# A change to a kernel

A Trainium2 kernel in raw Bass. Each change is traced through the code before it is run; then its result is given, and at the end why.

## The inputs

From the reference program:

~~~python
kernel_name = 'mk_adaln_ffn_d1_seqx_r4_936328'
_drawn_inputs = setup_inputs
def setup_inputs(seed: int=0):
    np.random.seed(seed)
    _w = jnp.asarray
    def _rec_inputs():
        import jax
        import jax.numpy as jnp
        _rk = jax.random.key(seed)
        x = -1.394e-06 + 0.9999 * jax.random.normal(jax.random.fold_in(_rk, 1), (16, 256, 512), jnp.float32)
        _lenS = 256 - jax.random.randint(jax.random.fold_in(_rk, 7), (16,), 0, max(1, 256 // 4) + 1, jnp.int32)
        _lenS2 = 256 - jax.random.randint(jax.random.fold_in(_rk, 8), (16,), 0, max(1, 256 // 4) + 1, jnp.int32)
        cond_2048 = -0.00499425 + 1.0058 * jax.random.normal(jax.random.fold_in(_rk, 11), (16, 512), jnp.float32)
        return (x, cond_2048)
    x, cond_2048 = _rec_inputs()
    def _L0_cond_setup():
        import jax, jax.numpy as jnp
        import numpy as np
        B, T, D = (16, 128, 512)
        key = jax.random.key(seed)
        k0, k1, k2, k3 = jax.random.split(key, 4)
        scale = 1.0 / np.sqrt(D)
        return {'initial_state': jax.random.normal(k0, (B, D), jnp.float32), 'inputs': jax.random.normal(k1, (B, T, D), jnp.float32), 'W_ih': jax.random.normal(k2, (D, 3 * D), jnp.float32) * scale, 'W_hh': jax.random.normal(k3, (D, 3 * D), jnp.float32) * scale, 'b_ih': jnp.zeros((3 * D,), jnp.float32), 'b_hh': jnp.zeros((3 * D,), jnp.float32)}
    _L0_cond_all = _L0_cond_setup()
    _L0_cond_in = {k: v for k, v in _L0_cond_all.items() if k in ('W_ih', 'W_hh', 'b_ih', 'b_hh')}
    del _L0_cond_all
    def _L0_ffn_setup():
        import jax, jax.numpy as jnp
        import numpy as np
        TOP_K = 2
        key = jax.random.key(seed)
        ks = jax.random.split(key, 5)
        B, T, D, E, H = (4, 512, 512, 8, 352)
        s = 1.0 / np.sqrt(D)
        sh = 1.0 / np.sqrt(H)
        return {'x': jax.random.normal(ks[0], (B, T, D), dtype=jnp.float32), 'Wg': jax.random.normal(ks[1], (E, D), dtype=jnp.float32) * s, 'W1': jax.random.normal(ks[2], (E, H, D), dtype=jnp.float32) * s, 'W2': jax.random.normal(ks[3], (E, H, D), dtype=jnp.float32) * s, 'W3': jax.random.normal(ks[4], (E, D, H), dtype=jnp.float32) * sh}
    _L0_ffn_all = _L0_ffn_setup()
    _L0_ffn_in = {k: v for k, v in _L0_ffn_all.items() if k in ('Wg', 'W1', 'W2', 'W3')}
    del _L0_ffn_all
    return {'x': x, 'cond_2048': cond_2048, 'L0_cond_W_ih': _L0_cond_in['W_ih'], 'L0_cond_W_hh': _L0_cond_in['W_hh'], 'L0_cond_b_ih': _L0_cond_in['b_ih'], 'L0_cond_b_hh': _L0_cond_in['b_hh'], 'L0_ffn_Wg': _L0_ffn_in['Wg'], 'L0_ffn_W1': _L0_ffn_in['W1'], 'L0_ffn_W2': _L0_ffn_in['W2'], 'L0_ffn_W3': _L0_ffn_in['W3']}
def setup_inputs(seed=0):
    import zlib
    import numpy as np
    out = dict(_drawn_inputs(seed))
    spreads = {'L0_cond_b_ih': (0.0, 0.1), 'L0_cond_b_hh': (0.0, 0.323)}
    factors = {'cond_2048': 3.616}
    for name, (base, spread) in spreads.items():
        noise = np.random.default_rng([zlib.crc32(name.encode()), seed]).standard_normal(out[name].shape)
        drawn = base * np.exp(spread * noise) if base else spread * noise
        out[name] = jnp.asarray(drawn.astype(out[name].dtype))
    for name, factor in factors.items():
        out[name] = (out[name] * factor).astype(out[name].dtype)
    return out
~~~

## The kernel

This version passes the check below. Parts that the changes do not touch are left out, as marked.

~~~python
from contextlib import ExitStack
import concourse.bass as bass
from concourse import mybir
F32 = mybir.dt.float32
F32R = mybir.dt.float32r
F16 = mybir.dt.float16
I32 = mybir.dt.int32
U32 = mybir.dt.uint32
ALU = mybir.AluOpType
ACT = mybir.ActivationFunctionType
AX_X = mybir.AxisListType.X
RMAX = bass.bass_isa.ReduceOp.max
P = 128
def gru_moe_kernel(nc, x_feat, x_tok, h0_feat, w_hh, b_feat, w_gate, w_units, w_inproj, out):
    CHUNKS, _, K, CHUNK_TOK = x_feat.shape
    B = h0_feat.shape[2]
    D = K * P
    M = 3 * K
    E = w_gate.shape[2]
    UNITS = w_units.shape[0]
    HE = UNITS * P // E
    WI = w_inproj.shape[0]
    MW = M // WI
    NTOK = CHUNKS * CHUNK_TOK
    T = NTOK // B
    BS = 4
    BTOK = BS * B
    UNITS_X = NTOK // P
    GS = P // B
    GROUPS = NTOK // P
    CAP = NTOK
    SLOTS = CAP // P
    DUMMY = E * SLOTS
    TILES = (2 * NTOK + E * (P - 1)) // P
    FULL = -((E * (P - 1) - 2 * NTOK) // P)
    NOBODY = 1 << 20
# ... lines 37 to 51 stand in the diff
        return (j + 7) // 2 if j < FULL else GROUPS
    BLOCKS = T // BS
    BATCH = M // 2
    def batch_at(t):
# ... lines 56 to 66 stand in the diff
        if (t + 1 - FIRST) % CYCLE == 0 and t + 1 >= FIRST:
            work += [("X", (t + 1 - FIRST) // CYCLE)]
        return work
    main = [b for t in range(T) for b in blocks(t)]
    LAST = GROUPS - 1
    tail = [("R1", LAST)]
    for j in range(MAIN_TILES, TILES + 2):
# ... lines 74 to 80 stand in the diff
            tail += [("B", j)]
        if j == MAIN_TILES:
            tail += [("R2", LAST)]
        if j - 1 < TILES:
            tail += [("T", j - 1)]
    TR_NO = {b: n for n, b in enumerate([b for b in main + tail if b[0] in ("T", "R1")
                                              or b[0] == "X" and b[1] <= MAIN_TILES])}
# ... lines 88 to 90 left out
    for b in main + tail:
# ... lines 92 to 117 left out
    with ExitStack() as ctx:
        def sb(name, shape, dt=F32):
            return ctx.enter_context(nc.sbuf_tensor(name, shape, dt))
        def ps(name, shape, dt=F32):
            return ctx.enter_context(nc.psum_tensor(name, shape, dt))
        def sem(name):
            return ctx.enter_context(nc.semaphore(name))
        ident = sb("ident", [P, P], F16)
        earlier = sb("earlier", [P, P], F16)
        ones = sb("ones", [P, P], F16)
# ... lines 128 to 137 left out
        mags = sb("mags", [P, 12])
# ... lines 139 to 156 left out
        xgt = sb("xgt", [P, 4 * D], F16)
# ... lines 158 to 163 left out
        WORK = 4 * D
        work = sb("work", [P, WORK // 4 + 2 * HE + HB * P])
# ... lines 166 to 190 left out
        top = sb("top", [P, 8])
# ... lines 192 to 200 left out
        pos_i = sb("pos_i", [P, 2], I32)
# ... lines 202 to 210 left out
        fold = sb("fold", [P, E])
        taken = sb("taken", [P, 1])
        next_v = sb("next_v", [P, E])
# ... lines 214 to 220 stand in the diff
        tsc = sb("tsc", [P, 4, 4])
        wi_sum = sb("wi_sum", [P, WI])
        wi_max_sb = sb("wi_max_sb", [P, WI])
        wi_pw = sb("wi_pw", [P, WI])
# ... lines 225 to 230 stand in the diff
        h_tok = nc.dram_tensor("h_tok", [NTOK, 2 * D], F16, kind="Internal").ap()
        meta = nc.dram_tensor("meta", [(DUMMY + 1) * P, 2], F32, kind="Internal").ap()
        gr_ps = ps("gr_ps", [P, K, 2, B])
# ... lines 234 to 238 left out
        gi_ps = ps("gi_ps", [P, 512])
        y_ps = ps("y_ps", [P, 512])
        tr_ps = ps("tr_ps", [P, 1024], F16)
        BATCH_BANKS = (gi_ps, b_ps)
        def route_ps(g):
            return a_ps if g < LAST else gi_ps
        small_loaded = sem("small_loaded")
# ... lines 246 to 252 stand in the diff
        consts = sem("consts")
        setup = sem("setup")
        whh_mag = sem("whh_mag")
        mags_summed = sem("mags_summed")
        max_ready = sem("max_ready")
        wi_mag = sem("wi_mag")
        wi_max = sem("wi_max")
        wi_scaled = sem("wi_scaled")
        wi_hi = sem("wi_hi")
# ... lines 262 to 272 stand in the diff
        gi_mm = sem("gi_mm")
        gi_taken = sem("gi_taken")
        gates_open = sem("gates_open")
# ... lines 276 to 313 left out
        def h_parts(t):
            g, s = divmod(t, GS)
            return hlog[:, g % 2, :, :, s * B:(s + 1) * B]
        def raw_in(e, w):
            if e == E - 1:
                return (place(7, RAW3, RAW3 + RAW2), place(7, 0, RAW2), work[:, 0:HB * D])[w]
            return place(RAW_SLOT[e], *((0, RAW2), (RAW2, RAW3), (RAW3, SLOT))[w])
        def split_out(e, w, i):
            at, size = ((UP1, UP2 // 2), (UP2, UP2 // 2), (UP3, HB * D))[w]
            return wexp[:, e, at + i * size:at + (i + 1) * size]
        def weights(e, w, i):
            at, size = ((UP1, UP2 // 2), (UP2, UP2 // 2), (UP3, HB * D))[w]
            return wexp[:, bass.ds(e, 1), at + i * size:at + (i + 1) * size]
# ... lines 327 to 333 stand in the diff
        def _(sp):
            def load_x(u):
                if u:
                    sp.wait_ge(x_lo, u)
# ... lines 338 to 344 stand in the diff
                    while r < (e + 1) * HE:
                        u, r0 = divmod(r, P)
                        n = min(P - r0, (e + 1) * HE - r)
                        sp.dma_start(up[:, :, r - e * HE:r - e * HE + n],
                                     w_units[u][:, w * K * P:(w + 1) * K * P].rearrange("p (c h) -> p c h", h=P)
                                     [:, :, r0:r0 + n]).then_inc(got, 16)
                        r += n
                    return
                rows = w_units.rearrange("u p n -> (u p) n")[:, 2 * K * P:3 * K * P]
                for b in range(HB):
                    n = min(P, HE - b * P)
# ... lines 356 to 364 stand in the diff
                sp.wait_ge(list_ready, g + 1)
                return sp.value_load(tile_list[j:j + 1, g:g + 1], min_val=0, max_val=DUMMY)
            def load_meta(j, v):
                sp.wait_ge(meta_stored, 32 * (min(stage(j), LAST) + 1))
                if j >= RING:
                    sp.wait_ge(y_added, 16 * (j - RING + 1))
                sp.dma_start(mt[:, j % RING], meta[bass.ds(v * P, P), :]).then_inc(mt_loaded[j % RING], 16)
            def load_scales(j, v):
                if j >= 4:
                    sp.wait_ge(ffn_ops, ffn(j - 4, "DOWN_SCALE"))
                elif j == 0:
                    sp.wait_ge(prep_scale, E)
                sp.dma_start(tsc[:, j % 4], etab[:, bass.ds((v >> 5) & 7, 1), :].rearrange("p o n -> p (o n)")
# ... lines 378 to 382 left out
            def store_rows(g):
                sp.wait_ge(tr_taken, TR_NO["R1", g] + 1)
                sp.dma_start(h_tok[g * P:(g + 1) * P], xrow[:]).then_inc(h_stored, 16)
            load_x(0)
            sp.dma_start(h_now[:, 1], h0_feat).then_inc(small_loaded, 16)
            sp.dma_start(bias[:], b_feat).then_inc(small_loaded, 16)
            sp.dma_start(wg_raw[:], w_gate).then_inc(small_loaded, 16)
            for k in range(K):
                sp.dma_start(whh_raw[:, k], w_hh[:, k]).then_inc(whh_loaded[k], 16)
            for p in range(WI):
                sp.dma_start(wi_raw(p), w_inproj[p]).then_inc(wi_loaded[p], 16)
            sp.wait_ge(wi_loaded[WI - 1], 16)
            load_x(1)
            sp.wait_ge(consts, 2)
            for e in range(3):
                load_raw(e)
            sp.wait_ge(filled, 1)
# ... lines 400 to 406 stand in the diff
                    i = OUT_AT.index(t)
                    sp.dma_start(out[i * n:(i + 1) * n], x_tok[i * n:(i + 1) * n]).then_inc(out_ready, 16)
                if t % GS == 6 and t // GS + 2 < UNITS_X:
                    load_x(t // GS + 2)
                if t % GS == 3 and t >= GS:
                    store_rows(t // GS - 1)
# ... lines 413 to 420 stand in the diff
            G = nc.gpsimd
            n_list = [0]
            def chain(ins):
                n_list[0] += 1
                ins.then_inc(list_ops, 1)
                pool.wait_ge(list_ops, n_list[0])
            def gather(j):
                pool.wait_ge(mt_loaded[j % RING], 16 * (j // RING + 1))
                there = min(stage(j), LAST) + 1
                pool.wait_ge(h_stored, 16 * there)
                if j - 2 > MAIN_TILES:
                    pool.wait_ge(x_mm, j - 2 - MAIN_TILES)
                elif j == MAIN_TILES + 1:
                    pool.wait_ge(gi_mm, 2 * BLOCKS)
                elif j:
                    last = j - 1 if j <= MAIN_TILES else j - 2
                    pool.wait_ge(tr_mm, TR_NO["X", last] + 1)
                else:
                    pool.wait_ge(prep_mag, 3 * E)
# ... lines 440 to 443 left out
            def add_rows(j):
                pool.wait_ge(y_taken, j + 1)
                if j:
                    pool.wait_ge(y_added, 16 * j)
                else:
                    pool.wait_ge(out_ready, 16 * len(OUT_AT))
                pool.indirect_dma_start(
                    out=out, out_offset=bass.IndirectOffsetOnAxis(ap=mt[:, j % RING, 0:1].bitcast(I32), axis=0),
                    in_=ysc[y_slot(j)], in_offset=None, compute_op=ALU.add,
                    bounds_check=NTOK - 1, oob_is_err=False).then_inc(y_added, 16)
# ... lines 454 to 463 left out
            def grow(g):
# ... lines 465 to 471 left out
                else:
                    chain(G.tensor_scalar(grown, fill[:], 0.0, None, ALU.is_gt))
                for i in range(3):
                    n = 1 << i
                    chain(G.tensor_tensor(scan[:, i + 1, E:2 * E], scan[:, i, E:2 * E],
                                          scan[:, i, E - n:2 * E - n], ALU.add))
                chain(G.tensor_tensor(ahead[:], row_no[:], tiles[:], ALU.subtract))
                chain(G.tensor_scalar(mine[:], scan[:, 3, E:2 * E], ahead[:, 0:1], None, ALU.is_equal))
                chain(G.tensor_tensor(mine[:], mine[:], grown, ALU.mult))
                chain(G.tensor_tensor(fold[:], mine[:], next_v[:], ALU.mult))
                for n in (4, 2, 1):
                    chain(G.tensor_tensor(fold[:, 0:n], fold[:, 0:n], fold[:, n:2 * n], ALU.add))
                chain(G.tensor_tensor(taken[:], taken[:], fold[:, 0:1], ALU.add))
                chain(G.tensor_tensor(tiles[:], tiles[:], scan[:, 3, 2 * E - 1:2 * E], ALU.add))
# ... lines 486 to 496 stand in the diff
            chain(G.affine_select(out=square[:, 0], in_=square[:, 0], compare_op=ALU.not_equal, fill=1.0,
# ... lines 498 to 506 stand in the diff
            pool.sem_inc(filled, 1)
            for raw in [raw_in(e, 2) for e in (0, 1, 2, 7)]:
                chain(G.memset(raw[HE - (HB - 1) * P:P, (HB - 1) * D:HB * D], 0.0))
            chain(G.memset(scan[:], 0.0))
            chain(G.memset(fill[:], 0.0))
            chain(G.memset(tiles[:], 0.0))
            chain(G.memset(taken[:], float(DUMMY)))
# ... lines 514 to 531 stand in the diff
                if t % GS == 4 and t >= GS:
                    append(t // GS - 1)
                    grow(t // GS - 1)
                for j in range(TILES):
                    if t == base(j) + 7:
# ... lines 537 to 546 stand in the diff
                if j >= MAIN_TILES + 2:
                    add_rows(j - 2)
            add_rows(TILES - 2)
            add_rows(TILES - 1)
            pool.wait_ge(y_added, 16 * TILES)
        @block.scalar
        def _(act):
# ... lines 554 to 561 stand in the diff
                             accum_out=x_sum[:]).then_inc(x_mag, 1)
            def x_high(u):
                act.wait_ge(x_scaled, u + 1)
                if u:
                    act.wait_ge(gi_mm, 4 * u)
                S.activation(xs[:, 0], x_raw[:], ACT.Copy, scale=x_sc[:]).then_inc(x_hi, 1)
            def wi_magnitude(p):
                act.wait_ge(wi_loaded[p], 16)
                if p:
                    act.wait_ge(wi_mag, p)
                else:
                    act.wait_ge(whh_mag, K)
                S.activation(prep_junk, wi_raw(p), ACT.Abs, accum_out=wi_sum[:, p:p + 1]).then_inc(wi_mag, 1)
            def wi_high(p):
                act.wait_ge(wi_scaled, p + 1)
# ... lines 577 to 585 stand in the diff
                            if e == 0:
                                act.wait_ge(setup, N_SETUP)
                            if e == 2:
                                act.wait_ge(wi_lo, WI)
                            if e == 4:
                                act.wait_ge(meta_filled, 16)
                            act.wait_ge(prep_lo, 3 * e)
                        if e == E - 1:
                            act.wait_ge(prep_lo, 3 * e + i)
                        S.activation(split_out(e, w, 0), raw_in(e, w), ACT.Copy, scale=prep_sc[:, w:w + 1]
                                     ).then_inc(prep_hi, 1)
            def seed(gh, values, seeded):
                S.activation(gh[:], values.unsqueeze(2).to_broadcast([P, K, 2, B]), ACT.Copy,
                             scale=scale(SC_SEED)).then_inc(seeded, 1)
            def gi_of(t, gate):
                i, at = t // BS, t % BS * B
                if t % BS == 0:
                    act.wait_ge(gi_taken, WI * i + 2 + gate)
                return gi[:, i % 2, gate * K:(gate + 1) * K, at:at + B]
            def gru_acts(t):
                act.wait_ge(gru_ops, gru(t, "R"))
                S.activation(rs[:], rpre[:], ACT.Sigmoid, scale=scale(SC_INV)).then_inc(sig_r, 1)
# ... lines 608 to 613 left out
                S.activation(nt[:], npre[:], ACT.Tanh).then_inc(tanh_n, 1)
                act.wait_ge(gru_ops, gru(t, "Z"))
                S.activation(zs[:], zpre[:], ACT.Sigmoid, scale=scale(SC_MINUS)).then_inc(sig_z, 1)
                if t + 1 < T and (t + 1) % BS:
                    seed(gz_ps, gi_of(t + 1, 1), z_seeded)
            def gate_sigmoid(j):
# ... lines 620 to 623 left out
                S.activation(sig[:], a_ps[:, 0:HE], ACT.Sigmoid, scale=inverse(j, 0)).then_inc(sig_a, 1)
# ... lines 625 to 628 left out
            def hidden_hi(j):
# ... lines 630 to 632 left out
                S.activation(hid16[:, 0, 0:HE], hid[:], ACT.Copy, scale=hscale[:, 0:1]).then_inc(hid_hi, 1)
            def take_turned(j):
# ... lines 635 to 637 left out
                S.copy(hidT[:].rearrange("p c t -> p (c t)"), tr_ps[:, 0:2 * HB * P]).then_inc(tr_taken, 1)
            def take_x(j):
                if j:
                    act.wait_ge(b_mm, j if j <= MAIN_TILES else j - 1)
                dst = xT[x_slot(j)].rearrange("p c t -> p (c t)")
                if j <= MAIN_TILES:
                    act.wait_ge(tr_mm, TR_NO["X", j] + 1)
                    S.copy(dst, tr_ps[:]).then_inc(tr_taken, 1)
                else:
                    act.wait_ge(x_mm, j - MAIN_TILES)
                    S.copy(dst, gn_bank[:].bitcast(F16)).then_inc(x_taken, 1)
            def take_rows(g):
# ... lines 650 to 652 left out
                act.wait_ge(x_mag, min(g + 3, UNITS_X))
                S.copy(xrow[:], tr_ps[:]).then_inc(tr_taken, 1)
            def take_y(j):
                act.wait_ge(d_mm, j + 1)
                if j:
                    act.wait_ge(y_added, 16 * (j if j < MAIN_TILES else j - 1))
                S.activation(ysc[y_slot(j)], y_ps[:], ACT.Copy, scale=yscale[:, j % 2:j % 2 + 1]
                             ).then_inc(y_taken, 1)
            def probabilities(g):
                act.wait_ge(route_ops, route(g, "GAP"))
                for i in range(2):
                    S.activation(meta_sb[:, g, i, 1:2], gap[:], ACT.Sigmoid,
                                 scale=sc[:, SC_GAP + i:SC_GAP + i + 1]).then_inc(probs, 1)
            x_magnitude(0)
            for k in range(K):
# ... lines 668 to 670 left out
                S.activation(prep_junk, whh_raw[:, k], ACT.Abs, accum_out=mags[:, k:k + 1]).then_inc(whh_mag, 1)
            x_high(0)
            wi_magnitude(0)
            for p in range(1, WI):
# ... lines 675 to 680 stand in the diff
            seed(gn_ps, bhn[:], n_seeded)
            seed(gz_ps, gi_of(0, 1), z_seeded)
            for t in range(T):
                gru_acts(t)
                j, s = divmod(t - FIRST, CYCLE)
                if j >= 0:
# ... lines 687 to 690 left out
                    elif s == 1:
                        magnitude(j)
                    elif s == 2:
# ... lines 694 to 696 left out
                if t >= GS and t % GS == 2:
                    take_rows(t // GS - 1)
                if t >= GS and t % GS == 3:
# ... lines 700 to 707 stand in the diff
                if t + 1 < T and (t + 1) % BS == 0:
                    seed(gz_ps, gi_of(t + 1, 1), z_seeded)
            take_rows(LAST)
            for j in range(MAIN_TILES, TILES):
# ... lines 712 to 714 left out
                if j > MAIN_TILES:
                    take_y(j - 2)
                else:
                    probabilities(LAST)
# ... lines 719 to 725 left out
        def _(dve):
            V = nc.vector
            n_setup = [0]
            def chain(ins):
# ... lines 730 to 740 stand in the diff
                V.scalar_tensor_tensor(out=xs[:, 1], in0=x_raw[:], scalar=x_sc[:], in1=xs[:, 0],
                                       op0=ALU.mult, op1=ALU.subtract).then_inc(x_lo, 1)
            def wi_scale(p):
                dve.wait_ge(wi_max, p + 1)
                powers(wi_pw[:, p:p + 1], wi_sc[:, p:p + 1], wi_max_sb[:, p:p + 1])
                chain(V.tensor_scalar(gi_inv[:, 0, p:p + 1], wi_pw[:, p:p + 1], 2.0 ** -28, x_pw[:],
                                      ALU.mult, ALU.mult))
                dve.sem_inc(wi_scaled, 1)
            def wi_low(p):
                dve.wait_ge(wi_hi, p + 1)
                V.scalar_tensor_tensor(out=wih[:, p, 1], in0=wi_raw(p), scalar=wi_sc[:, p:p + 1], in1=wih[:, p, 0],
                                       op0=ALU.mult, op1=ALU.subtract).then_inc(wi_lo, 1)
            def take_batch(n):
                i, q = divmod(n, 2)
                dve.wait_ge(gi_mm, n + 1)
                for a in range(2):
                    p = 2 * q + a
                    m = MW * p
                    V.scalar_tensor_tensor(
                        out=gi[:, i % 2, m:m + MW],
                        in0=BATCH_BANKS[q][:, a * MW * BTOK:(a + 1) * MW * BTOK].rearrange("p (m t) -> p m t", t=BTOK),
                        scalar=gi_inv[:, i // 2 % 2, p:p + 1],
                        in1=gi_bias[:, m:m + MW].unsqueeze(2).to_broadcast([P, MW, BTOK]),
                        op0=ALU.mult, op1=ALU.add).then_inc(gi_taken, 1)
            def powers(pw, s, mag):
                chain(V.tensor_scalar(mag, mag, 2.0 ** -40, None, ALU.max))
                chain(V.tensor_scalar(pw.bitcast(I32), mag.bitcast(I32), 0x7F800000, None, ALU.bitwise_and))
                chain(V.tensor_scalar(s.bitcast(I32), pw.bitcast(I32), -1.0, float((127 + 14 + 127) << 23),
# ... lines 769 to 790 stand in the diff
                                               in1=split_out(e, w, 0), op0=ALU.mult, op1=ALU.subtract
                                               ).then_inc(prep_lo, 1)
            def gru_step(t):
                now, new = t % 2, (t + 1) % 2
                i, at = t // BS, t % BS * B
                gi_n = gi[:, i % 2, 2 * K:M, at:at + B]
# ... lines 797 to 801 left out
                def halves(dst, gh):
                    op(V.tensor_reduce(dst, gh[:].rearrange("p k a b -> p k b a"), AX_X, ALU.add))
                if t % BS == 0:
                    dve.wait_ge(gi_taken, WI * (i + 1))
# ... lines 806 to 903 left out
            chain(V.tensor_reduce(mags[:, 5:6], h_now[:, 1].rearrange("p k b -> p (k b)"), AX_X, ALU.max,
                                  apply_absolute_value=True))
            chain(V.tensor_reduce(mags[:, 6:7], wg_raw[:].rearrange("p k e -> p (k e)"), AX_X, ALU.max,
                                  apply_absolute_value=True))
# ... lines 908 to 912 left out
            dve.sem_inc(mags_summed, 1)
            dve.wait_ge(max_ready, 1)
# ... lines 915 to 929 left out
            for k in range(K):
                chain(V.tensor_scalar(whh[:, 0, k], whh_raw[:, k], scale(SC_W), None, ALU.mult))
            for k in range(K):
                chain(V.scalar_tensor_tensor(out=whh[:, 1, k], in0=whh_raw[:, k], scalar=scale(SC_W),
                                             in1=whh[:, 0, k], op0=ALU.mult, op1=ALU.subtract))
                wi_scale(k)
                if k:
                    wi_low(k - 1)
            assert n_setup[0] == N_SETUP, n_setup
# ... lines 939 to 944 stand in the diff
                    take_batch(work[1])
                j, s = divmod(t - FIRST, CYCLE)
                if j >= 0:
                    if s == 0:
                        gate(j)
                    elif s == 1:
                        hidden(j)
                    elif s == 2:
# ... lines 953 to 955 left out
                if t >= GS:
                    g, s = divmod(t - GS, GS)
                    if s == 2:
                        choose(g)
                    elif s == 3:
                        take_ranks(g)
                    elif s == 4:
# ... lines 963 to 972 stand in the diff
                hidden(j)
                if j == MAIN_TILES:
                    take_ranks(LAST)
                    positions(LAST)
# ... lines 977 to 979 left out
        def _(pe):
            def recur(t):
                h = h_parts(t - 1 if t else 2 * GS - 1)
# ... lines 983 to 1005 left out
            def project(n):
                i, q = divmod(n, 2)
                pe.wait_ge(x_lo, i // 2 + 1)
                if n >= 2:
# ... lines 1010 to 1015 stand in the diff
                    if n < 2 and b == 0:
                        pe.wait_ge(wi_lo, p + 1)
                    for c, (x_part, w_part) in enumerate(PARTS):
                        for k in range(K):
                            mm = pe.matmul(BATCH_BANKS[q][:, m * BTOK:(m + 1) * BTOK],
                                           wih[:, p, w_part, (b * K + k) * P:(b * K + k + 1) * P],
                                           xs[:, x_part, k, at:at + BTOK],
# ... lines 1023 to 1025 left out
            def expert_of(j):
                g = stage(j)
                pe.wait_ge(list_ready, g + 1)
                v = pe.value_load(tile_list[j:j + 1, g:g + 1], min_val=0, max_val=DUMMY)
                experts[j] = (v >> 5) & 7
            def up(j, w):
                if w == 0:
                    if j <= MAIN_TILES:
                        pe.wait_ge(tr_taken, TR_NO["X", j] + 1)
                    else:
                        pe.wait_ge(x_taken, j - MAIN_TILES)
                    if j:
                        pe.wait_ge(ffn_ops, ffn(j - 1, "GATE"))
                    else:
                        pe.wait_ge(prep_lo, 3 * E)
                    if ROUTED_BEFORE_A[j]:
                        pe.wait_ge(route_ops, route(ROUTED_BEFORE_A[j] - 1, "COUNT"))
                else:
                    if j:
                        pe.wait_ge(ffn_ops, ffn(j - 1, "HID"))
                    pe.wait_ge(gi_taken, 2 * (BATCH_BEFORE_B[j] + 1))
                dst = (a_ps, b_ps)[w][:, 0:HE]
                for i, (a, b) in enumerate(PARTS):
                    part = weights(experts[j], w, b).rearrange("p o (k h) -> p (o k) h", k=K)
                    for k in range(K):
                        mm = pe.matmul(dst, xT[x_slot(j)][:, a * K + k], part[:, k],
# ... lines 1052 to 1058 stand in the diff
                    dst = gn_bank[:].bitcast(F16)
                    if j - 1 > MAIN_TILES:
                        pe.wait_ge(x_taken, j - 1 - MAIN_TILES)
                elif TR_NO["X", j]:
                    pe.wait_ge(tr_taken, TR_NO["X", j])
                for c in range(2 * K):
                    mm = pe.transpose(dst[:, c * P:(c + 1) * P], xg[x_slot(j)][:, c * P:(c + 1) * P], ident[:])
                mm.then_inc(tr_mm if j <= MAIN_TILES else x_mm, 1)
            def turn_hidden(j):
# ... lines 1068 to 1070 left out
                for i in range(2):
                    for b in range(HB):
                        at = (i * HB + b) * P
# ... lines 1074 to 1087 left out
            def turn_rows(g):
# ... lines 1089 to 1094 left out
                if g == LAST:
                    pe.wait_ge(gru_ops, gru(T - 1, "H_LO"))
                    pe.wait_ge(gi_taken, WI * BLOCKS)
                h = hlog[:, g % 2]
                for i in range(2):
                    for k in range(K):
                        at = (i * K + k) * P
                        mm = pe.transpose(tr_ps[:, at:at + P], h[:, k, i], ident[:])
# ... lines 1103 to 1107 left out
                                       start=(i == 0 and k == 0), stop=(i == 1 and k == K - 1))
                mm.then_inc(score_mm, 1)
            def ranks(g):
                pe.wait_ge(route_ops, route(g, "PAIRS"))
# ... lines 1112 to 1120 stand in the diff
                elif kind == "T":
                    turn_hidden(n)
                elif kind == "X":
                    turn_x(n)
                elif kind == "D0":
                    down(n, DOWN[0:5])
                elif kind == "D1":
                    down(n, DOWN[5:9])
                elif kind == "R1":
                    turn_rows(n)
                elif kind == "R2":
# ... lines 1132 to 1147 left out
def kernel(x, cond_2048, L0_cond_W_ih, L0_cond_W_hh, L0_cond_b_ih, L0_cond_b_hh,
# ... lines 1149 to 1154 left out
    B, T, D = x.shape
    K, M = D // P, 3 * D // P
    E, H, _ = np.asarray(L0_ffn_W1).shape
    STEPS, WI = 32, 4
    CHUNKS, TOK = T // STEPS, STEPS * B
# ... lines 1160 to 1190 left out
~~~

## The check

Each version is built for the chip and then run in the instruction-level simulator with its race detector on. The run must end, and the outputs must be finite and agree with the reference within bounds. A version can fail by a data race, a semaphore race, a deadlock, NaN or inf, wrong values, a read of memory that it has not written, or a refusal by the build. The simulator fills memory that was never written with NaN and refuses most reads of bytes that still belong to an earlier tile.

## Change 1, to the kernel above

~~~diff
--- before.py
+++ after.py
@@ -37,15 +37,15 @@
     HB = 3
     PARTS = ((0, 0), (0, 1), (1, 0))
     assert GS == 8 and E == 8 and HE == 352 and TILES == 71 and FULL == 57
-    FIRST = 48
+    FIRST = 52
     CYCLE = 4
     MAIN_TILES = (T - FIRST) // CYCLE
-    MAG_AT = (0, 4, 8, 13, 17, 23, 27, 37)
+    MAG_AT = tuple((5 * e, 5 * e + 1, 5 * e + 2) for e in range(7)) + ((41, 42, 38),)
+    HIGH_AT = tuple((5 * e + 5, 5 * e + 6, 5 * e + 7) for e in range(7)) + ((45, 47, 49),)
+    ORDER = ((0, 1, 2),) * 7 + ((1, 0, 2),)
     RAW_SLOT = (7, 6, 5, 6, 7, 6, 7, 7)
     RAW_AFTER = {3: 1, 4: 0, 5: 3, 6: 4, 7: 6}
-    ORDER = ((0, 1, 2),) * 7 + ((1, 0, 2),)
-    SPLIT_STEP = (1,) * 7 + (2,)
-    OUT_AT = (10, 18, 29, 38)
+    OUT_AT = (12, 22, 32, 42)
     def base(j):
         return FIRST + CYCLE * j
     def stage(j):
@@ -56,11 +56,17 @@
         i, s = divmod(t, BS)
         return [("G", 2 * (i + 1) + s - 2)] if s >= 2 and i + 1 < BLOCKS else []
     def blocks(t):
-        work = batch_at(t)
+        work = [("P1", e) for e in range(E) if t == max(MAG_AT[e]) + 1]
+        work += [("P2", e) for e in range(E) if t == max(MAG_AT[e]) + 2]
+        if t // GS + 1 < UNITS_X and t % GS < 2:
+            work += [("X1" if t % GS == 0 else "X2", t // GS + 1)]
+        work += batch_at(t)
         j, s = divmod(t - FIRST, CYCLE)
         if j >= 0:
             before = [("T", j - 1)], [("D0", j - 1)], [("D1", j - 1)], []
             work += ([("A", j)], [("B", j)], [], [])[s] + (before[s] if j else [])
+        if t >= FIRST - 3 and s == 1:
+            work += [("E", j + 1)]
         g, s = divmod(t - GS, GS)
         if g >= 0 and s in (2, 3):
             work += [("R1" if s == 2 else "R2", g)]
@@ -74,7 +80,7 @@
         if j < TILES:
             tail += [("A", j)]
         if j + 1 < TILES:
-            tail += [("X", j + 1)]
+            tail += [("E", j + 1), ("X", j + 1)]
         if j - 2 >= MAIN_TILES - 1:
             tail += [("D0", j - 2), ("D1", j - 2)]
         if j < TILES:
@@ -214,7 +220,10 @@
         tiles = sb("tiles", [P, 1])
         tile_list = sb("tile_list", [P, GROUPS + 1], I32)
         prep_sum = sb("prep_sum", [P, 3])
-        prep_max_sb = sb("prep_max_sb", [P, 3])
+        prep_bits = sb("prep_bits", [P, 3], I32)
+        prep_exp = sb("prep_exp", [P, 3], F16)
+        prep_top = sb("prep_top", [P, 1])
+        prep_diag = sb("prep_diag", [P, 3], F16)
         prep_pw = sb("prep_pw", [P, 3])
         prep_sc = sb("prep_sc", [P, 3])
         etab = sb("etab", [P, E, 4])
@@ -225,6 +234,10 @@
         wi_sc = sb("wi_sc", [P, WI])
         x_sum = sb("x_sum", [P, 1])
         x_max_sb = sb("x_max_sb", [P, 1])
+        x_bits = sb("x_bits", [P, 1], I32)
+        x_exp = sb("x_exp", [P, 1], F16)
+        x_top = sb("x_top", [P, 1])
+        x_diag = sb("x_diag", [P, 1], F16)
         x_pw = sb("x_pw", [P, 1])
         x_sc = sb("x_sc", [P, 1])
         gi_inv = sb("gi_inv", [P, 2, WI])
@@ -246,7 +259,7 @@
         whh_loaded = [sem(f"whh_loaded_{k}") for k in range(K)]
         x_loaded = sem("x_loaded")
         wi_loaded = [sem(f"wi_loaded_{p}") for p in range(WI)]
-        raw_loaded = [sem(f"raw_loaded_{e}") for e in range(E)]
+        raw_loaded = [[sem(f"raw_loaded_{e}_{w}") for w in range(3)] for e in range(E)]
         filled = sem("filled")
         meta_filled = sem("meta_filled")
         out_ready = sem("out_ready")
@@ -262,11 +275,18 @@
         wi_lo = sem("wi_lo")
         x_mag = sem("x_mag")
         x_max = sem("x_max")
+        x_measured = sem("x_measured")
+        x_turned = sem("x_turned")
+        x_topped = sem("x_topped")
+        x_spread = sem("x_spread")
         x_scaled = sem("x_scaled")
         x_hi = sem("x_hi")
         x_lo = sem("x_lo")
         prep_mag = sem("prep_mag")
-        prep_max = sem("prep_max")
+        prep_measured = sem("prep_measured")
+        prep_turned = sem("prep_turned")
+        prep_topped = sem("prep_topped")
+        prep_spread = sem("prep_spread")
         prep_scale = sem("prep_scale")
         prep_hi = sem("prep_hi")
         prep_lo = sem("prep_lo")
@@ -327,7 +347,12 @@
         def wi_raw(p):
             n = MW * K * P
             return spare[:, 2 * SLOT + p * n:2 * SLOT + (p + 1) * n]
-        RAW_DMAS = [16 * (2 * (((e + 1) * HE - 1) // P - e * HE // P + 1) + HB) for e in range(E)]
+        RAW_DMAS = [[16 * n for n in (u, u, HB)] for u in
+                    (((e + 1) * HE - 1) // P - e * HE // P + 1 for e in range(E))]
+        TURNED = y_ps[0:3, 0:P]
+        SPREAD = y_ps[:, P:P + 3]
+        X_TURNED = gi_ps[0:1, BATCH * BTOK:BATCH * BTOK + P]
+        X_SPREAD = gi_ps[:, 0:1]
         N_BIAS, N_CONSTS, N_SETUP = 2, 21, 64
         block = ctx.enter_context(nc.Block())
         @block.sync
@@ -338,7 +363,7 @@
                 c, at = divmod(u * P, CHUNK_TOK)
                 sp.dma_start(x_raw[:], x_feat[c][:, :, at:at + P]).then_inc(x_loaded, 16)
             def load_units(e, w):
-                got = raw_loaded[e]
+                got = raw_loaded[e][w]
                 if w < 2:
                     up = raw_in(e, w).rearrange("p (k h) -> p k h", k=K)
                     r = e * HE
@@ -356,9 +381,13 @@
                     sp.dma_start(raw_in(e, 2)[0:n, b * D:(b + 1) * D],
                                  rows[e * HE + b * P:e * HE + b * P + n]).then_inc(got, 16)
             def load_raw(e):
-                if e in RAW_AFTER:
-                    sp.wait_ge(prep_lo, 3 * (RAW_AFTER[e] + 1))
-                for w in range(3):
+                for w in ORDER[RAW_AFTER[e]] if e in RAW_AFTER and e < E - 1 else (2, 1, 0):
+                    if e in RAW_AFTER and e < E - 1:
+                        sp.wait_ge(prep_lo, 3 * RAW_AFTER[e] + w + 1)
+                    elif e == E - 1:
+                        sp.wait_ge(prep_lo, 3 * (RAW_AFTER[e] + (w < 2)))
+                        if w == 2:
+                            sp.wait_ge(prep_mag, 3 * (E - 1))
                     load_units(e, w)
             def tile_of(j):
                 g = stage(j)
@@ -400,7 +429,7 @@
             sp.dma_start(meta.rearrange("(p n) c -> p (n c)", p=P), filler[:]).then_inc(meta_filled, 16)
             for t in range(T):
                 for e, before in RAW_AFTER.items():
-                    if t == MAG_AT[before] + 8:
+                    if t == HIGH_AT[before][0] + 1:
                         load_raw(e)
                 if t in OUT_AT:
                     n = NTOK // len(OUT_AT)
@@ -413,8 +442,9 @@
                 for j in range(TILES):
                     if t == base(j) - 6:
                         take_up(j)
-            store_rows(LAST)
             for j in range(MAIN_TILES + 2, TILES):
+                if stage(j) == LAST and stage(j - 1) < LAST:
+                    store_rows(LAST)
                 take_up(j)
         @block.gpsimd
         def _(pool):
@@ -486,11 +516,6 @@
                 chain(G.tensor_tensor(tiles[:], tiles[:], scan[:, 0, 2 * E:2 * E + 1], ALU.add))
                 chain(G.tensor_tensor(next_v[:], next_v[:], grown, ALU.add))
                 G.tensor_copy(tile_list[:, g:g + 1], taken[:]).then_inc(list_ready, 1)
-            def most_of_x(u):
-                pool.wait_ge(x_mag, u + 1)
-                if u:
-                    pool.wait_ge(x_scaled, u)
-                G.partition_all_reduce(x_max_sb[:], x_sum[:], P, RMAX).then_inc(x_max, 1)
             chain(G.memset(square[:, 0], 0.0))
             chain(G.memset(square[:, 1], 1.0))
             chain(G.iota(row_i[:], pattern=[[0, 1]], base=0, channel_multiplier=1))
@@ -498,9 +523,6 @@
                                   base=0, pattern=[[-1, P]], channel_multiplier=1))
             G.affine_select(out=square[:, 1], in_=square[:, 1], compare_op=ALU.is_gt, fill=0.0,
                             base=0, pattern=[[1, P]], channel_multiplier=-1).then_inc(consts, 1)
-            most_of_x(0)
-            pool.wait_ge(mags_summed, 1)
-            G.partition_all_reduce(mags[:, 7:10], mags[:, 4:7], P, RMAX).then_inc(max_ready, 1)
             chain(G.memset(filler[:], 0.0))
             chain(G.iota(filler[:].rearrange("p (n c) -> p n c", c=2)[:, :, 0:1].bitcast(I32),
                          pattern=[[0, DUMMY + 1], [0, 1]], base=NOBODY, channel_multiplier=0))
@@ -514,18 +536,14 @@
             chain(G.iota(meta_sb[:, :, :, 0:1].rearrange("p g i c -> p g (i c)").bitcast(I32),
                          pattern=[[P, GROUPS], [0, 2]], base=0, channel_multiplier=1))
             pool.sem_inc(consts, 1)
+            pool.wait_ge(x_mag, 1)
+            G.partition_all_reduce(x_max_sb[:], x_sum[:], P, RMAX).then_inc(x_max, 1)
+            pool.wait_ge(mags_summed, 1)
+            G.partition_all_reduce(mags[:, 7:10], mags[:, 4:7], P, RMAX).then_inc(max_ready, 1)
             for p in range(WI):
                 pool.wait_ge(wi_mag, p + 1)
                 G.partition_all_reduce(wi_max_sb[:, p:p + 1], wi_sum[:, p:p + 1], P, RMAX).then_inc(wi_max, 1)
             for t in range(T):
-                for e in range(E):
-                    if t == MAG_AT[e] + 2:
-                        pool.wait_ge(prep_mag, 3 * (e + 1))
-                        if e:
-                            pool.wait_ge(prep_scale, e)
-                        G.partition_all_reduce(prep_max_sb[:], prep_sum[:], P, RMAX).then_inc(prep_max, 1)
-                if t % GS == 1 and t // GS + 1 < UNITS_X:
-                    most_of_x(t // GS + 1)
                 for j in range(TILES):
                     if t == base(j) - 4:
                         gather(j)
@@ -537,10 +555,10 @@
                         add_rows(j)
             gather(MAIN_TILES + 1)
             gather(MAIN_TILES + 2)
+            add_rows(MAIN_TILES - 1)
             append(LAST)
             grow(LAST)
             grow(GROUPS)
-            add_rows(MAIN_TILES - 1)
             for j in range(MAIN_TILES, TILES):
                 if j + 3 < TILES:
                     gather(j + 3)
@@ -554,8 +572,10 @@
             S = nc.scalar
             def x_magnitude(u):
                 act.wait_ge(x_loaded, 16 * (u + 1))
-                if u:
-                    act.wait_ge(x_max, u)
+                if u > 1:
+                    act.wait_ge(x_measured, u - 1)
+                elif u:
+                    act.wait_ge(x_max, 1)
                 if u >= 3:
                     act.wait_ge(h_stored, 16 * (u - 2))
                 S.activation(xrow[:, 0:K * P], x_raw[:].rearrange("p k t -> p (k t)"), ACT.Abs,
@@ -577,9 +597,20 @@
                 S.activation(wih[:, p, 0], wi_raw(p), ACT.Copy, scale=wi_sc[:, p:p + 1]).then_inc(wi_hi, 1)
             def prep(t):
                 for e in range(E):
-                    s = t - MAG_AT[e]
-                    i, off = divmod(s - 4, SPLIT_STEP[e])
-                    if 0 <= i < 3 and off == 0:
+                    if t in MAG_AT[e]:
+                        w = MAG_AT[e].index(t)
+                        act.wait_ge(raw_loaded[e][w], RAW_DMAS[e][w])
+                        if e:
+                            act.wait_ge(prep_measured, e)
+                        if t:
+                            act.wait_ge(prep_mag, sum(a < t for at in MAG_AT for a in at))
+                        else:
+                            act.wait_ge(wi_mag, WI)
+                        raw = raw_in(e, w)
+                        S.activation(xgt[:, 0:raw.shape[1]], raw, ACT.Abs, accum_out=prep_sum[:, w:w + 1]
+                                     ).then_inc(prep_mag, 1)
+                    if t in HIGH_AT[e]:
+                        i = HIGH_AT[e].index(t)
                         w = ORDER[e][i]
                         act.wait_ge(prep_scale, e + 1)
                         if i == 0:
@@ -675,6 +706,7 @@
                 wi_magnitude(p)
                 wi_high(p - 1)
             wi_high(WI - 1)
+            x_magnitude(1)
             act.wait_ge(setup, N_SETUP)
             act.wait_ge(gates_open, 1)
             seed(gr_ps, gi_of(0, 0), r_seeded)
@@ -700,8 +732,8 @@
                     probabilities(t // GS - 1)
                 if t >= FIRST - 1 and s == CYCLE - 1:
                     take_x(j + 1)
-                if t % GS == 0 and t // GS + 1 < UNITS_X:
-                    x_magnitude(t // GS + 1)
+                if t % GS == 6 and t // GS + 2 < UNITS_X:
+                    x_magnitude(t // GS + 2)
                 if t % GS == 4 and t // GS + 1 < UNITS_X:
                     x_high(t // GS + 1)
                 prep(t)
@@ -730,11 +762,34 @@
                 n_setup[0] += 1
                 ins.then_inc(setup, 1)
                 dve.wait_ge(setup, n_setup[0])
+            def exponents(bits, exp, sums):
+                chain(V.tensor_scalar(bits, sums.bitcast(I32), 0x7F800000, None, ALU.bitwise_and))
+                return V.tensor_scalar(exp, bits, 2.0 ** -23, 87.0, ALU.mult, ALU.max)
+            def largest(top, diag, turned, n):
+                chain(V.tensor_reduce(top[0:n], turned, AX_X, ALU.max))
+                return V.tensor_scalar(diag[0:n, 0:n], ident[0:n, 0:n], top[0:n, 0:1], None, ALU.mult)
+            def scales(pw, s, spread):
+                chain(V.tensor_scalar(pw.bitcast(I32), spread, 2.0 ** 23, None, ALU.mult))
+                chain(V.tensor_scalar(s.bitcast(I32), spread, -(2.0 ** 23), float((127 + 14 + 127) << 23),
+                                      ALU.mult, ALU.add))
+            def x_measure(u):
+                dve.wait_ge(x_mag, u + 1)
+                if u > 1:
+                    dve.wait_ge(x_turned, u - 1)
+                exponents(x_bits[:], x_exp[:], x_sum[:]).then_inc(x_measured, 1)
+            def x_largest(u):
+                dve.wait_ge(x_turned, u)
+                if u > 1:
+                    dve.wait_ge(x_spread, u - 1)
+                largest(x_top, x_diag, X_TURNED, 1).then_inc(x_topped, 1)
             def x_scale(u):
-                dve.wait_ge(x_max, u + 1)
-                powers(x_pw[:], x_sc[:], x_max_sb[:])
                 if u:
+                    dve.wait_ge(x_spread, u)
+                    scales(x_pw[:], x_sc[:], X_SPREAD)
                     chain(V.tensor_scalar(gi_inv[:, u % 2], wi_pw[:], 2.0 ** -28, x_pw[:], ALU.mult, ALU.mult))
+                else:
+                    dve.wait_ge(x_max, 1)
+                    powers(x_pw[:], x_sc[:], x_max_sb[:])
                 dve.sem_inc(x_scaled, 1)
             def x_low(u):
                 dve.wait_ge(x_hi, u + 1)
@@ -769,22 +824,25 @@
                                       ALU.mult, ALU.add))
             def prep(t):
                 for e in range(E):
-                    s = t - MAG_AT[e]
-                    if 0 <= s < 3:
-                        dve.wait_ge(raw_loaded[e], RAW_DMAS[e])
-                        V.tensor_reduce(prep_sum[:, s:s + 1], raw_in(e, s), AX_X, ALU.max,
-                                        apply_absolute_value=True).then_inc(prep_mag, 1)
-                    if s == 3:
-                        dve.wait_ge(prep_max, e + 1)
+                    s = t - max(MAG_AT[e])
+                    if s == 0:
+                        dve.wait_ge(prep_mag, 3 * (e + 1))
+                        exponents(prep_bits[:], prep_exp[:], prep_sum[:]).then_inc(prep_measured, 1)
+                    elif s == 1:
+                        dve.wait_ge(prep_turned, e + 1)
+                        largest(prep_top, prep_diag, TURNED, 3).then_inc(prep_topped, 1)
+                    elif s == 2:
+                        dve.wait_ge(prep_spread, e + 1)
                         if e:
                             dve.wait_ge(prep_hi, 3 * e)
-                        powers(prep_pw[:], prep_sc[:], prep_max_sb[:])
+                            dve.wait_ge(prep_lo, 3 * e)
+                        scales(prep_pw[:], prep_sc[:], SPREAD)
                         chain(V.tensor_scalar(etab[:, e, 0:2], prep_pw[:, 0:2], 2.0 ** -14, scale(SC_IH),
                                               ALU.mult, ALU.mult))
                         V.tensor_scalar(etab[:, e, 2:4], prep_pw[:, 2:3].to_broadcast([P, 2]), 2.0 ** -28, None,
                                         ALU.mult).then_inc(prep_scale, 1)
-                    i, off = divmod(s - 5, SPLIT_STEP[e])
-                    if 0 <= i < 3 and off == 0:
+                    if t - 1 in HIGH_AT[e]:
+                        i = HIGH_AT[e].index(t - 1)
                         w = ORDER[e][i]
                         dve.wait_ge(prep_hi, 3 * e + i + 1)
                         V.scalar_tensor_tensor(out=split_out(e, w, 1), in0=raw_in(e, w), scalar=prep_sc[:, w:w + 1],
@@ -939,6 +997,7 @@
             wi_low(WI - 1)
             take_batch(0)
             take_batch(1)
+            x_measure(1)
             for t in range(T):
                 gru_step(t)
                 for work in batch_at(t):
@@ -963,10 +1022,14 @@
                         positions(g)
                 prep(t)
                 if t // GS + 1 < UNITS_X:
-                    if t % GS == 3:
+                    if t % GS == 0:
+                        x_largest(t // GS + 1)
+                    elif t % GS == 1:
                         x_scale(t // GS + 1)
                     elif t % GS == 5:
                         x_low(t // GS + 1)
+                    elif t % GS == 7 and t // GS + 2 < UNITS_X:
+                        x_measure(t // GS + 2)
             choose(LAST)
             for j in range(MAIN_TILES, TILES):
                 gate(j)
@@ -1010,6 +1073,8 @@
                     pe.wait_ge(gi_taken, 2 * (n - 1))
                 if q and n > 1 and B_BEFORE_BATCH[n]:
                     pe.wait_ge(ffn_ops, ffn(B_BEFORE_BATCH[n] - 1, "HID"))
+                if n >= 2 and not q and (i + 1) // 2 < UNITS_X:
+                    pe.wait_ge(x_scaled, (i + 1) // 2 + 1)
                 at = i % 2 * BTOK
                 for m in range(BATCH):
                     p, b = divmod(q * BATCH + m, MW)
@@ -1052,7 +1117,6 @@
                                        start=(i == 0 and k == 0), stop=(i == 2 and k == K - 1))
                 mm.then_inc((a_mm, b_mm)[w], 1)
             def turn_x(j):
-                expert_of(j)
                 pe.wait_ge(x_gathered[j % 2], 16 * (j // 2 + 1))
                 dst = tr_ps[:]
                 if j > MAIN_TILES:
@@ -1112,9 +1176,34 @@
                 pe.matmul(route_ps(g)[:, 0:E], earlier[:], pairs[:], start=True, stop=True)
                 pe.matmul(route_ps(g)[:, E:2 * E], ones[:], pairs[:], start=True, stop=True
                           ).then_inc(rank_mm, 1)
+            def turn_exponents(e):
+                pe.wait_ge(prep_measured, e + 1)
+                if e:
+                    pe.wait_ge(prep_scale, e)
+                pe.matmul(TURNED, prep_exp[:], ident[:], start=True, stop=True).then_inc(prep_turned, 1)
+            def spread_exponents(e):
+                pe.wait_ge(prep_topped, e + 1)
+                pe.matmul(SPREAD, ones[0:3, :], prep_diag[0:3, :], start=True, stop=True).then_inc(prep_spread, 1)
+            def turn_x_exponent(u):
+                pe.wait_ge(x_measured, u)
+                pe.wait_ge(gi_taken, 8 * u - 6)
+                pe.matmul(X_TURNED, x_exp[:], ident[:], start=True, stop=True).then_inc(x_turned, 1)
+            def spread_x_exponent(u):
+                pe.wait_ge(x_topped, u)
+                pe.matmul(X_SPREAD, ones[0:1, :], x_diag[0:1, :], start=True, stop=True).then_inc(x_spread, 1)
             def run(work):
                 kind, n = work[0], work[1]
-                if kind == "A":
+                if kind == "P1":
+                    turn_exponents(n)
+                elif kind == "P2":
+                    spread_exponents(n)
+                elif kind == "X1":
+                    turn_x_exponent(n)
+                elif kind == "X2":
+                    spread_x_exponent(n)
+                elif kind == "E":
+                    expert_of(n)
+                elif kind == "A":
                     up(n, 0)
                 elif kind == "B":
                     up(n, 1)
~~~

### Trace

1. Hunks in order, without judgement.
 - `FIRST` goes 48 to 52. `MAG_AT` becomes triples (5e, 5e+1, 5e+2), last (41, 42, 38). `HIGH_AT` is new: (5e+5, 5e+6, 5e+7), last (45, 47, 49). `SPLIT_STEP` goes and `OUT_AT` moves.
 - `blocks(t)` gains P1, P2, X1, X2 and E; the tail gains E.
 - Buffers: `prep_max_sb` goes; `prep_bits`, `prep_exp`, `prep_top`, `prep_diag` and `x_bits`, `x_exp`, `x_top`, `x_diag` come.
 - Semaphores: `raw_loaded` splits per (e, w); `x_measured`, `x_turned`, `x_topped`, `x_spread` and the `prep_` counterparts are new.
 - `RAW_DMAS` is per w. Views: `TURNED` and `SPREAD` in `y_ps`, `X_TURNED` and `X_SPREAD` in `gi_ps`.
 - SP: `load_raw` waits per w and is triggered at `HIGH_AT[before][0] + 1`; `store_rows(LAST)` moves.
 - Pool: the per-unit x and per-expert all-reduces go, the setup ones move later, and `add_rows(MAIN_TILES - 1)` moves up.
 - ACT: `x_magnitude(1)` before the loop, then `x_magnitude(t // GS + 2)` at `t % GS == 6`; weight magnitudes now run here.
 - DVE: `exponents`, `largest`, `scales`, `x_measure`, `x_largest`.
 - PE: four small matmuls, a wait in `project`, and `expert_of` becomes its own block.

2. Geometry: B = 16, T = 256, NTOK = 4096, P = 128, so `UNITS_X` = 32 and GS = 8. K = 4, M = 12, BATCH = 6, BTOK = 64. `X_TURNED` covers columns 384 to 511 of `gi_ps`, which ends exactly at the 2 KiB bank. `TURNED` and `SPREAD` take columns 0 to 130 of `y_ps`. Both fit.

3. Are the new matmuls sound? `matmul(TURNED, prep_exp, ident)` contracts 128 rows of F16 [128,3] with [128,128] into [3,128]. The spread uses `ones[0:3, :]` and the [3,3] diagonal and gives [128,3]. Each uses `start=True` and accumulates onto nothing. The exponents are integers up to 254, exact in F16. The `y_ps` reader of TURNED increments `prep_topped` before the spread writes, and P1 of the next expert waits `prep_scale`. The bank's next user is D0 at t = 57, while P2 of expert 7 is at t = 44.

4. Is the scale arithmetic the old one? The floor 87 is 127 − 40, matching `2.0 ** -40`. The pair `spread * 2^23` and `268·2^23 − spread·2^23` reproduces the bits that `powers` forms. For the expert weights the source changes from a maximum to a sum of absolutes, which bounds the maximum from above and costs some bits; the hi/lo split keeps accuracy.

5. First trip of the x chain. Before the loop, ACT runs `x_magnitude(1)`: `x_loaded` ≥ 32, supplied by `load_x(0)` and `load_x(1)`, and `x_max` ≥ 1. DVE `x_measure(1)` increments `x_measured`. PE at t = 0 runs X1: `gi_taken` ≥ 2, given by `take_batch(0)`. DVE x_largest(1) is at t = 0, PE X2 at t = 1, DVE x_scale(1) at t = 1. `project(2)` has i = 1 and waits `x_scaled` ≥ 2, met at t = 1. `x_high(1)` is at ACT t = 4, `x_low(1)` at DVE t = 5, so `x_lo` reaches 2. No cycle so far.

6. Does the moved Pool setup order starve anyone? The memsets and iotas need only their own chain, then `x_mag` ≥ 1 and `mags_summed`. SP waits for `consts` ≥ 2, which precedes the all-reduces. That also places the tail memsets of `raw_in(e, 2)` ahead of `x_max`, on which ACT depends. Nothing waits in a ring here.

7. The weight chain for expert 0. ACT takes magnitudes at t = 0, 1, 2; `prep_mag` reaches 3. DVE t = 2 measures, t = 3 `largest`, t = 4 `scales`. ACT casts high at t = 5, 6, 7 (`HIGH_AT[0]`), DVE writes low at t = 6, 7, 8 through `if t - 1 in HIGH_AT[e]`.

8. Now SP at t = 6. `RAW_AFTER[4] = 0`, and `HIGH_AT[0][0] + 1` = 6, so `load_raw(4)` runs. Its order is ORDER[0] = (0, 1, 2) with `sp.wait_ge(prep_lo, 3 * RAW_AFTER[e] + w + 1)`: values 1, 2, 3. In the same trip, after it, stands `if t % GS == 6 and t // GS + 2 < UNITS_X: load_x(t // GS + 2)`, that is `load_x(2)`. So `load_x(2)` is issued only once `prep_lo` ≥ 3.

9. Question: does anything ahead of the third low half need `load_x(2)`? ACT at t = 6 executes `x_magnitude(t // GS + 2)` = `x_magnitude(2)`, whose first line is `act.wait_ge(x_loaded, 16 * (u + 1))` = 48. Only two x loads precede, giving 32. `prep(t)` comes after `x_magnitude` in the ACT loop, so `prep(6)`, which holds the high cast of w = 1, is behind that wait.

10. Closing the ring with values: ACT holds at `x_loaded` ≥ 48 with `prep_hi` = 1. DVE has done the low half of w = 0 at its t = 6, so `prep_lo` = 1; at t = 7 its w = 1 half needs `prep_hi` ≥ 2. SP has passed `prep_lo` ≥ 1, loaded w = 0 of expert 4 and stands at `prep_lo` ≥ 2. `load_x(2)` sits behind that on the same in-order stream. SP waits on DVE, DVE on ACT, ACT on SP.

11. Could another issuer supply `x_loaded`? `load_x` appears only in the SP block: twice in the preamble and at `t % GS == 6`. SP's loop trips before 6 contain no x load. The old code had ACT ask for unit u+1 at `t % GS == 0`, two steps after SP's load, and `load_raw(4)` triggered at t = 8, after `load_x(2)`; both margins are gone.

12. Remaining raw loads: `load_raw(3)` at t = 11 ends on DVE t = 13 before `load_x(3)` at 14. For `load_raw(7)` at t = 36, the waits end with `prep_lo` = 21 at t = 38, where `load_x(6)` also stands; the last high cast is at t = 37, so ACT is not blocked there. The t = 6 place is the one that closes.

13. The omitted lines of `gru_acts` and `gru_step` cannot raise `x_loaded`. The cycle needs no particular timing, occurs at t = 6 and precedes any output. No printed race or bad read was found before it. Forecast: the run hangs on every schedule.

Verdict before the run: it deadlocks (chance of passing: 3 in 100).

### Result

The version deadlocked.

~~~text
DeadlockException: Deadlock detected!
simulate(): machine quiescent with 5 timeline(s) still parked — deadlock:
  Core 0: ACT waits for SP, SP waits for DVE, DVE waits for ACT.
  Core 0: ACT is stuck at I-4959 (EventSemaphore, just before kernel.py:581): x_loaded (Sem105) is 32 and must be >= 48. SP I-114 (DMACopy, kernel.py:364) would add 16, but comes 6 instructions after I-106, where SP is stuck; 29 more instructions would add to it.
  Core 0: SP is stuck at I-106 (DMACopy, kernel.py:373): prep_lo (Sem163) is 1 and must be >= 2. DVE I-9792 (TensorScalarPtr, kernel.py:848) would add 1, but comes 12 instructions after I-9772, where DVE is stuck; 22 more instructions would add to it.
  Core 0: DVE is stuck at I-9772 (EventSemaphore, just before kernel.py:870): sig_r (Sem172) is 7 and must be >= 8. ACT I-4968 (Activation, kernel.py:638) would add 1, but comes 5 instructions after I-4959, where ACT is stuck; 248 more instructions would add to it.
  Core 0: PE is stuck at I-19710 (EventSemaphore, just before kernel.py:1051): gru_ops (Sem171) is 72 and must be >= 78. DVE I-9773 (TensorTensor, kernel.py:870) would add 1, but comes 1 instruction after I-9772, where DVE is stuck; 2487 more instructions would add to it.
  Core 0: PL is stuck at I-2535 (EventSemaphore, just before kernel.py:490): route_ops (Sem179) is 0 and must be >= 13. DVE I-9899 (TensorReduce, kernel.py:893) would add 1, but comes 72 instructions after I-9772, where DVE is stuck; 447 more instructions would add to it.
~~~

## Trying a fix

Step 10 closes this ring: ACT needs `x_loaded` 48, SP needs `prep_lo` 2, DVE needs `sig_r` 8. Step 12 skips its twin: `load_raw(5)` at t = 21 waits for `prep_lo` 12 ahead of `load_x(4)`. Both unit loads must precede the raw loads.

~~~diff
--- before.py
+++ after.py
@@ -429,4 +429,6 @@
             sp.dma_start(meta.rearrange("(p n) c -> p (n c)", p=P), filler[:]).then_inc(meta_filled, 16)
             for t in range(T):
+                if t % GS == 5 and t // GS + 2 < UNITS_X:
+                    load_x(t // GS + 2)
                 for e, before in RAW_AFTER.items():
                     if t == HIGH_AT[before][0] + 1:
@@ -436,6 +438,4 @@
                     i = OUT_AT.index(t)
                     sp.dma_start(out[i * n:(i + 1) * n], x_tok[i * n:(i + 1) * n]).then_inc(out_ready, 16)
-                if t % GS == 6 and t // GS + 2 < UNITS_X:
-                    load_x(t // GS + 2)
                 if t % GS == 3 and t >= GS:
                     store_rows(t // GS - 1)
~~~

`load_x(2)` and `load_x(4)` now precede `load_raw(4)` and `load_raw(5)`; their `x_lo` waits are met by DVE at t = 5 and 21, before ACT asks at 6 and 22. `load_x(6)` follows `load_raw(7)`, whose last wait is met at DVE t = 38 without ACT's held work. The guard on `x_raw` and the load count stay. The remaining risk is a fault past t = 6, chiefly in the reordered tail, where lines are left out. Chance of passing: 77 in 100.

The patched version passed the check.

The run confirms that the patched version ends with no deadlock and right values; it was not run on a chip. The move of `load_x` ahead of the raw loads cures both rings, though the twin at t = 21 was never run alone. "Both unit loads must precede the raw loads" is too strong: `load_x(2)` need only precede the wait for `prep_lo` 2, and `load_x(4)` the wait for `prep_lo` 12. The price is that `load_raw(5)` now starts behind `load_x(4)` and its `x_lo` wait.

## Why change 1 failed

Each engine's stream is issued in order, so a wait holds everything behind it. The message shows it: the DMA that would raise `x_loaded` comes 6 instructions after the one where SP is stuck.

Before the change, `load_raw(4)` at t = 8 and `load_raw(5)` at t = 21 asked for low halves that DVE finished at t = 7 and 20. `HIGH_AT[before][0] + 1` starts them at t = 6 and 21, the trip in which DVE writes the first of the three halves; the other two follow in the next two trips. The change also moved ACT's `x_magnitude(2)` from t = 8 to t = 6 and `x_magnitude(4)` from t = 24 to t = 22, each ahead of that trip's `prep(t)`. ACT therefore asks for the unit while SP still waits for halves that need ACT's later work.

The Trainium skill's "Debugging Trainium Hangs" names unsatisfiable waits as a cause, so a chip would hang too. No chip run shows it.

The trace in hindsight. Steps 8 to 10 decided it.

Step 10's `prep_hi` ≥ 2 wait is real but not where DVE parks: it stops earlier, in `gru_step(7)` at `sig_r` ≥ 8.

Step 12 is false in "The t = 6 place is the one that closes". It skips `load_raw(5)`: `HIGH_AT[3]` is (20, 21, 22), so SP starts at t = 21 and needs `prep_lo` 12 before `load_x(4)` at 22. That half needs ACT's cast at t = 22, which stands behind `x_magnitude(4)`. No run shows this second ring; the patched version lacks it, since `load_x(4)` comes first in SP's trip t = 21.

Step 13 rested on left-out lines; the message supports it.

To carry over. When a change moves a consumer's wait to an earlier loop step, or lets a load block on partial progress, list every load queued behind that wait on the issuing engine. Check each trip for a consumer that stands ahead of the awaited work.
